# A change to a kernel

A Trainium2 kernel in raw Bass. Each change is traced through the code before it is run; then its result is given, and at the end why.

## The inputs

From the reference program:

~~~python
kernel_name = 'mk_flamingo_gated_d2_seqx_r4_4ac92a'
~~~

The reference program's inputs, by name, type and shape:

~~~text
x: float32 [8, 256, 256]
ctx_1024: float32 [8, 120, 256]
mask_Bx1xS2_bk0: bool [8, 1, 120]
mask_SxS2_fk0: float32 [256, 120]
mask_BxS2_bf0: bool [8, 120]
g_xattn: float32 [2]
g_ffn: float32 [2]
L0_xattn_Wq: float32 [256, 256]
L0_xattn_bq: float32 [256]
L0_xattn_Wk: float32 [256, 256]
L0_xattn_bk: float32 [256]
L0_xattn_Wv: float32 [256, 256]
L0_xattn_bv: float32 [256]
L0_xattn_Wo: float32 [256, 256]
L0_xattn_bo: float32 [256]
L0_ffn_Wq: float32 [16, 64, 256]
L0_ffn_Wk: float32 [16, 64, 256]
L0_ffn_Wv: float32 [8, 64, 256]
L0_ffn_Ws: float32 [16, 8, 256]
L0_ffn_Wd: float32 [16, 8, 256]
L0_ffn_Wo: float32 [8, 256, 64]
L1_xattn_W_q: float32 [256, 256]
L1_xattn_b_q: float32 [256]
L1_xattn_W_k: float32 [256, 256]
L1_xattn_b_k: float32 [256]
L1_xattn_W_v: float32 [256, 256]
L1_xattn_b_v: float32 [256]
L1_xattn_W_o: float32 [256, 256]
L1_xattn_b_o: float32 [256]
L1_ffn_Wg: float32 [256, 12]
L1_ffn_Wup: float32 [12, 256, 1024]
L1_ffn_bup: float32 [12, 1024]
L1_ffn_Wdown: float32 [12, 1024, 256]
L1_ffn_bdown: float32 [12, 256]
~~~

## The kernel

This version passes the check below. Parts that the changes do not touch are left out, as marked.

~~~python
from contextlib import ExitStack
import numpy as np
import concourse.bass as bass
from concourse import mybir
from concourse.alu_op_type import AluOpType as ALU
ACT = mybir.ActivationFunctionType
AX_X = mybir.AxisListType.X
F32 = mybir.dt.float32
F16 = mybir.dt.float16
BF16 = mybir.dt.bfloat16
I32 = mybir.dt.int32
U8 = mybir.dt.uint8
P = 128
SPLIT = 64.0
UNSPLIT = 1.0 / SPLIT ** 2
# ... lines 16 to 21 left out
B, SQ, D = 8, 256, 256
SK = 120
H = 16
DK = D // H
DH = 64
# ... lines 27 to 29 left out
TPB = SQ // P
C = D // P
class Chain:
    def __init__(self, eng, sem, per=0, turn=0):
        self.eng, self.sem, self.base, self.per, self.n = eng, sem, turn * per, per, 0
# ... lines 35 to 44 left out
def bcast_mid(ap, n):
    return ap.unsqueeze(1).to_broadcast([ap.shape[0], n, ap.shape[1]])
def matmul3(pe, out, terms):
    last = None
    for n, (lhs, rhs) in enumerate(terms):
        pe.matmul(out, lhs[0], rhs[0], start=(n == 0), stop=False)
        pe.matmul(out, lhs[0], rhs[1], start=False, stop=False)
        last = pe.matmul(out, lhs[1], rhs[0], start=False, stop=(n == len(terms) - 1))
    return last
# ... lines 54 to 76 left out
SETUP_BANKS = 4
STRAIGHT_AFTER = 11
def setup_stage(nc, a, s):
    with ExitStack() as ctx:
# ... lines 81 to 88 left out
        rows = sb("bias_rows", [8, P])
# ... lines 90 to 92 left out
        ps = ctx.enter_context(nc.psum_tensor("setup_psum", [P, SETUP_BANKS + 1, 512], F32))
# ... lines 94 to 130 left out
        def _(act):
# ... lines 132 to 140 left out
            for g, (_, dst, _) in enumerate(groups):
                act.wait_ge(transposed, g + 1)
                act.activation(flat(dst[0]), ps[:, g % SETUP_BANKS, :], ACT.Copy, scale=SPLIT).then_inc(hi_made, 1)
                if g == STRAIGHT_AFTER:
                    act.wait_ge(w_loaded[6], 64)
                    for n in range(4):
                        act.activation(s.w0[n][:, 0], raw0[n][:], ACT.Copy, scale=SPLIT).then_inc(act_step, 1)
                    act.wait_ge(w_loaded[7], 16)
                    act.activation(s.wg[:, 0], rawwg[:], ACT.Copy, scale=SPLIT).then_inc(act_step, 1)
# ... lines 150 to 152 left out
        def _(pool):
# ... lines 154 to 162 left out
            chain(pool.iota(s.row[:], [[0, 1]], base=0, channel_multiplier=1))
            b2 = lambda k: a[k].rearrange("(m p) -> m p", p=P)
            for n, k in enumerate(("L0_xattn_bq", "L0_xattn_bk", "L1_xattn_b_q", "L1_xattn_b_k")):
                pool.dma_start(rows[2 * n:2 * n + 2, :], b2(k)).then_inc(small_loaded, 16)
            row = lambda k: a[k].rearrange("(o n) -> o n", o=1)
            for n, k in enumerate(("L0_xattn_bv", "L1_xattn_b_v")):
                pool.dma_start(s.bv[:, n, :], row(k).partition_broadcast(P)).then_inc(small_loaded, 16)
            for n, k in enumerate(("L0_xattn_bo", "L1_xattn_b_o")):
                pool.dma_start(s.bo[:, n, :], row(k).partition_broadcast(P)).then_inc(small_loaded, 16)
            pool.dma_start(gates[:, 0:2], row("g_xattn").partition_broadcast(P)).then_inc(small_loaded, 16)
            pool.dma_start(gates[:, 2:4], row("g_ffn").partition_broadcast(P)).then_inc(small_loaded, 16)
# ... lines 174 to 177 left out
        def _(pe):
            pe.wait_ge(ident_made, 1)
            for g, (src, _, load) in enumerate(groups):
# ... lines 181 to 183 left out
                for j in range(4):
                    last = pe.transpose(ps[:, g % SETUP_BANKS, j * P:(j + 1) * P], src[j], s.ident[:])
                last.then_inc(transposed, 1)
            pe.wait_ge(small_loaded, 16 * SMALL_LOADS)
            pe.transpose(ps[:, SETUP_BANKS, 0:8], rows[:], s.ident[0:8, 0:8])
            pe.transpose(ps[:, SETUP_BANKS, 8:8 + E1 * 8], rowsu[:], s.ident[0:E1 * 8, 0:E1 * 8]).then_inc(transposed, 1)
        @block.vector
        def _(dve):
# ... lines 192 to 194 left out
            for g, (_, dst, _) in enumerate(groups):
# ... lines 196 to 200 left out
                dve.scalar_tensor_tensor(flat(dst[1]), ps[:, g % SETUP_BANKS, :], SPLIT, flat(dst[0]),
                                         ALU.mult, ALU.subtract).then_inc(bank_done, 1)
                if g == STRAIGHT_AFTER + 1:
                    for n in range(4):
                        dve.wait_ge(act_step, n + 1)
                        dve.scalar_tensor_tensor(s.w0[n][:, 1], raw0[n][:], SPLIT, s.w0[n][:, 0], ALU.mult, ALU.subtract)
                    dve.wait_ge(act_step, 5)
                    dve.scalar_tensor_tensor(s.wg[:, 1], rawwg[:], SPLIT, s.wg[:, 0], ALU.mult, ALU.subtract)
            dve.wait_ge(transposed, len(groups) + 1)
            both = lambda ap: ap.rearrange("p (l w m) -> p l w m", l=2, w=2)
            for w, scale in enumerate((1.0, DK ** -0.5)):
                dve.tensor_scalar(both(s.bqk[:])[:, :, w], both(ps[:, SETUP_BANKS, 0:8])[:, :, w], scale, None, ALU.mult)
            dve.tensor_reduce(s.odd_of[:], s.head_of[:].rearrange("p (j i) -> p i j", i=2), AX_X, ALU.add)
# ... lines 214 to 223 stand in the diff
                limb = bf16_part(left)
                left -= limb
                chain(dve.tensor_scalar(s.limb[:, n:n + 1], s.row_f[:], float(n), limb, ALU.is_equal, ALU.mult))
            chain(dve.tensor_reduce(s.first[:], s.limb[:], AX_X, ALU.add))
            dve.tensor_copy(s.mask_w[:, 1], s.first[:].to_broadcast([P, P]))
# ... lines 229 to 234 left out
            for n in range(2):
                dve.tensor_scalar(s.bv[:, n, :], s.bv[:, n, :], SPLIT, None, ALU.mult)
                chain(dve.tensor_scalar(s.bo16[:, n, 0], s.bo[:, n, :], SPLIT, None, ALU.mult))
                dve.scalar_tensor_tensor(s.bo16[:, n, 1], s.bo[:, n, :], SPLIT, s.bo16[:, n, 0], ALU.mult, ALU.subtract)
# ... lines 239 to 259 left out
ROWS32 = 32
HG = 4
BACK = 2 * TPB
def xattn_stage(nc, a, s, layer):
    t = f"x{layer}_"
    w = (s.w0, s.w1)[layer]
    with ExitStack() as ctx:
# ... lines 267 to 275 left out
        qt = two("qt", [P, 2, C, SQ], F16)
# ... lines 277 to 280 left out
        mb = two("mb", [P, SK], BF16)
        keep = two("keep", [P, SK])
        live = two("live", [P, 1])
        mx = two("mx", [P, HG])
        pr = two("pr", [P, HG, SK])
        pt = two("pt", [SK, 2, HG, P], F16)
# ... lines 287 to 290 left out
        ps = ctx.enter_context(nc.psum_tensor(t + "ps", [P, 8, 512], F32))
        front, back = ps[:, 0, :], ps[:, 1, :]
        S = lambda u: ps[:, 2 + u % 2, 0:HG * SK].rearrange("p (h k) -> p h k", h=HG)
        PT = lambda u: ps[0:SK, 4 + u % 2, :].rearrange("p (h q) -> p h q", h=HG)
        O = lambda ti: ps[:, 6 + ti, 0:H * (DK + 1)].rearrange("p (h d) -> p h d", h=H)
# ... lines 296 to 303 left out
        s_ready = sem("s_ready")
        s_max = sem("s_max")
# ... lines 306 to 310 left out
        o_done = sem("o_done")
# ... lines 312 to 315 left out
        rows_zeroed = sem("rows_zeroed") if layer == 1 else None
        step = sem("step")
        block = ctx.enter_context(nc.Block())
        def earlier(b, u, lag, do):
            if u >= lag and b < B:
                do(b, u - lag)
            elif u < lag and b >= 1:
                do(b - 1, u - lag + XA_UNITS)
# ... lines 324 to 346 left out
        def _(act):
            def evacuate(b, j):
                par = b % 2
                act.wait_ge(front_ready, XA_FRONT * b + j + 1)
                if j == XN_T:
                    ins = act.activation(xt[par][:, 0].rearrange("p c q -> p (c q)"), front, ACT.Copy, scale=SPLIT)
                elif j == CTX_T:
                    ins = act.activation(ct[par][:, 0].rearrange("p c k -> p (c k)"), front[:, 0:C * SK], ACT.Copy, scale=SPLIT)
                elif j == Q_T:
                    for to in (qf[par], qt[par][:, 0]):
                        for m in range(C):
                            ins = act.activation(to[:, m, :], front[:, m * SQ:(m + 1) * SQ], ACT.Identity,
                                                 bias=s.bqk[:, 4 * layer + m:4 * layer + m + 1], scale=UNSPLIT)
                else:
                    for m in range(C):
                        ins = act.activation(kf[par][:, m, :], front[:, m * SK:(m + 1) * SK], ACT.Identity,
                                             bias=s.bqk[:, 4 * layer + 2 + m:4 * layer + 3 + m], scale=UNSPLIT / DK ** 0.5)
                ins.then_inc(act_front, 1)
            def spread_keys(b):
                par = b % 2
                act.wait_ge(front_done, XA_FRONT_CREDIT + XA_FRONT * b + K_T + 1)
                for i in range(2):
                    ins = act.activation(km[par][:].rearrange("p l m h k -> p (l m) h k")[:, :, i, :],
                                         ks[par][:].rearrange("p l m k -> p (l m) k"), ACT.Copy, scale=s.odd_of[:, i:i + 1])
                ins.then_inc(km_ready, 1)
            def exps(b, u):
                n = XA_UNITS * b + u
                act.wait_ge(s_max, n + 1)
                if n >= 2:
                    act.wait_ge(pt_ready, n - 1)
                for h in range(HG):
                    ins = act.activation(pr[u % 2][:, h, :], S(u)[:, h, :], ACT.Exp, bias=mx[u % 2][:, h:h + 1])
                ins.then_inc(p_ready, 1)
            def pt_part(b, u):
# ... lines 381 to 384 left out
                act.activation(pt[u % 2][:, 0], PT(u), ACT.Copy, scale=SPLIT).then_inc(pt_hi, 1)
            def back_hi(b, ti):
                act.wait_ge(back_ready, BACK * b + 2 * ti + 1)
                act.activation(cnt[:, ti, 0], back[:, 0:D].rearrange("p (c q) -> p c q", c=C),
                               ACT.Copy).then_inc(act_back, 1)
# ... lines 390 to 392 left out
            for b in range(B + 1):
                for u in range(XA_UNITS):
                    earlier(b, u, XA_LAG - 1, pt_part)
# ... lines 396 to 407 left out
        def _(pe):
            pair = lambda ap, c, lo, n: tuple(ap[:, hl, c, lo:lo + n] for hl in range(2))
            def project(b, j):
# ... lines 411 to 418 left out
                elif j == CTX_T:
# ... lines 420 to 423 left out
                elif j == V_:
# ... lines 425 to 431 left out
            def score(b, u):
                n, par = XA_UNITS * b + u, b % 2
                if u == 0:
                    pe.wait_ge(km_ready, b + 1)
                    pe.wait_ge(mask_ready, b + 1)
                if n >= 2:
                    pe.wait_ge(p_ready, n - 1)
                ti, r = u // 4, u % 4
                rows = slice(ROWS32 * r, ROWS32 * r + ROWS32)
                first = True
                if layer == 1:
# ... lines 443 to 449 stand in the diff
                                         km[par][rows, kl, m, :, :], start=False, stop=(m == C - 1 and n == 2))
                last.then_inc(s_ready, 1)
            def transposes(b, u):
                n = XA_UNITS * b + u
# ... lines 454 to 456 left out
                for h in range(HG):
                    last = pe.transpose(PT(u)[:, h, :], pr[u % 2][:, h, :], s.ident[:])
                last.then_inc(pt_ready, 1)
            def times_v(b, u):
                ti = u // 4
                if u % 4 == 0 and b >= 1:
                    pe.wait_ge(o_done, TPB * (b - 1) + ti + 1)
# ... lines 464 to 466 left out
                for h, head in enumerate(heads(u)):
                    last = matmul3(pe, O(ti)[:, head, :],
                                   [(tuple(pt[u % 2][:, hl, h, :] for hl in range(2)),
                                     tuple(va[b % 2][:, hl, head, :] for hl in range(2)))])
                last.then_inc(pv_done, 1)
            def back_transposes(b, ti):
                if BACK * b + 2 * ti >= 1:
                    pe.wait_ge(back_done, BACK * b + 2 * ti)
                pe.wait_ge(o_done, TPB * b + ti + 1)
# ... lines 476 to 478 left out
            def back_product(b, ti):
                pe.wait_ge(back_done, BACK * b + 2 * ti + 1)
                for hl in range(2):
                    pe.matmul(back[:, 0:D], s.e16[:], s.bo16[:, layer, hl, :], start=(hl == 0), stop=False)
                for c in range(C):
                    for n, (cl, wl) in enumerate(((0, 0), (0, 1), (1, 0))):
# ... lines 485 to 490 left out
            score(0, 0)
            score(0, 1)
            for b in range(B + 1):
                for u in range(XA_UNITS):
                    earlier(b, u, 1, transposes)
                    earlier(b, u, XA_LAG, times_v)
# ... lines 497 to 507 left out
                    if b < B and u + 2 < XA_UNITS:
                        score(b, u + 2)
                    elif b < B - 1 and u + 2 >= XA_UNITS:
                        score(b + 1, u + 2 - XA_UNITS)
        @block.vector
        def _(dve):
# ... lines 514 to 517 left out
            def normalised_x(b):
                for ti in range(TPB):
                    tile = TPB * b + ti
                    ins = dve.tensor_scalar(xn[b % 2][:, ti, :], s.x[:, tile, :], s.mv[:, tile, 0:1], s.rstd[:, tile:tile + 1],
                                            ALU.subtract, ALU.mult)
                ins.then_inc(xn_ready, 1)
            def masks(b):
                par = b % 2
                dve.wait_ge(loaded[par], 32 * (b // 2 + 1))
                dve.tensor_copy(mb[par][:], m_in[par][:]).then_inc(mask_ready, 1)
# ... lines 528 to 535 left out
            def evacuate(b, j):
# ... lines 537 to 548 left out
                elif j == Q_T:
                    dve.tensor_tensor(qt[par][:, 1], qf[par][:], qt[par][:, 0], ALU.subtract).then_inc(front_done, 1)
# ... lines 551 to 564 left out
            def maxima(b, u):
                n = XA_UNITS * b + u
                dve.wait_ge(s_ready, n + 1)
                if n >= 2:
                    dve.wait_ge(p_ready, n - 1)
                dve.tensor_reduce(mx[u % 2][:], S(u), AX_X, ALU.max, negate=True).then_inc(s_max, 1)
# ... lines 571 to 574 left out
            def normalise(b, ti):
                dve.wait_ge(pv_done, XA_UNITS * b + 4 * ti + 4)
                if b >= 1:
                    dve.wait_ge(back_ready, BACK * (b - 1) + 2 * ti + 1)
                chain(dve.reciprocal(rs[:, ti, :], O(ti)[:, :, DK]))
                if layer == 0:
                    chain(dve.tensor_scalar(rs[:, ti, :], rs[:, ti, :], live[b % 2][:], None, ALU.mult))
                dve.tensor_tensor(cn[:, ti, :].rearrange("p (h d) -> p h d", h=H), O(ti)[:, :, 0:DK],
                                  bcast(rs[:, ti, :], DK), ALU.mult).then_inc(o_done, 1)
# ... lines 584 to 629 left out
FF_AT = {what: j for j, what in enumerate(FF_ORDER)}
# ... lines 631 to 634 left out
def bank_uses():
# ... lines 636 to 645 left out
    return {use: n for n, use in enumerate(uses)}
# ... lines 647 to 649 left out
HIGH = {use: n for n, use in enumerate(HIGHS)}
LOW = {use: n for n, use in enumerate(use for use in USE if use[1][0] in LOW_KINDS)}
# ... lines 652 to 656 left out
VW = DH + 1
SPREAD = 4
# ... lines 659 to 661 left out
def ffn_stage(nc, a, s):
    t = "f_"
    pv_d = nc.dram_tensor("expert_values", (SQ, E0, 2 * DH), F16).ap()
    mix_d = nc.dram_tensor("value_mix", (SQ, E0, 2 * H), F16).ap()
    v_d = nc.dram_tensor("head_values", (SQ, H, 2 * VW), F16).ap()
    at_d = nc.dram_tensor("head_outputs", (SQ, H, 2 * DH), F16).ap()
    mask_d = [nc.dram_tensor(f"output_mask{i}", (SQ, H, 2 * E0), F16).ap() for i in range(2)]
    with ExitStack() as ctx:
# ... lines 670 to 674 left out
        qt = two("qt", [P, 2, H // 2, SQ], F16)
        kt = two("kt", [P, 2, H // 2, SQ], F16)
# ... lines 677 to 684 left out
        pv_row = sb("pv_row", [P, TPB, E0, 2 * DH], F16)
        pv_in_t = sb("pv_in_t", [P, GROUPS, 2 * DH], F16)
# ... lines 687 to 689 left out
        v_row = sb("v_row", [P, GROUPS, 2, 2 * VW], F16)
        vh = two("vh", [P, TPB, H, 2 * VW], F16)
        nb = two("nb", [P, TPB])
        pr = two("pr", [P, TPB, SQ])
        pt = two("pt", [P, 2, TPB, TPB, P], F16)
        rs = two("rs", [P, 2 * TPB])
        at = sb("at", [P, TPB, H8, 2, DH])
        at_row = sb("at_row", [P, TPB, H, 2 * DH], F16)
        at_in_t = sb("at_in_t", [P, GROUPS, 2, 2 * DH], F16)
        mask_row = sb("mask_row", [P, TPB, H8, 2, E0, 2], F16)
        mask_in_t = sb("mask_in_t", [P, GROUPS * 2 * E0, 2], F16)
        spread_z = sb("spread_z", [P, GROUPS, 2, E0, TG], F16)
# ... lines 702 to 710 stand in the diff
        low_done = sem("low_done")
        x_done, z_done, out_done = sem("x_done"), sem("z_done"), sem("out_done")
        gates_ready = sem("gates_ready")
        mix_hi, rows_made = sem("mix_hi"), sem("rows_made")
        pv_out, pv_in = sem("pv_out"), sem("pv_in")
# ... lines 716 to 721 left out
        s_ready = sem("s_ready")
        s_max = sem("s_max")
        p_ready = sem("p_ready")
        pt_ready = sem("pt_ready")
        pt_hi = sem("pt_hi")
        pt_done = sem("pt_done")
        pv_done = sem("pv_done")
        rs_done, o_done = sem("rs_done"), sem("o_done")
# ... lines 730 to 740 stand in the diff
                return pv_row[:, r, :, 0:DH], pv_row[:, r, :, DH:2 * DH], 1.0 / SPLIT
            if what == F_Q:
                return qt[b % 2][:, 0, 2 * r:2 * r + 2, :], qt[b % 2][:, 1, 2 * r:2 * r + 2, :], UNSPLIT
            if what == F_K:
                return kt[b % 2][:, 0, 2 * r:2 * r + 2, :], kt[b % 2][:, 1, 2 * r:2 * r + 2, :], UNSPLIT / DH ** 0.5
            rows = v_row[:, SPREAD * r:SPREAD * r + SPREAD].rearrange("p g x c -> p (g x) c")
            return rows[:, :, 0:DH], rows[:, :, VW:VW + DH], 1.0 / SPLIT
        @block.sync
        def _(sp):
# ... lines 750 to 781 left out
            def head_values(b, par, ti):
                tiles = slice(ti * GT, ti * GT + GT)
# ... lines 784 to 799 left out
            def heads_back(b, ti):
                tiles = slice(ti * GT, ti * GT + GT)
# ... lines 802 to 833 left out
        def _(pool):
# ... lines 835 to 841 left out
            chain(pool.memset(v_row[:, :, :, DH:DH + 1], 1.0))
            chain(pool.memset(v_row[:, :, :, VW + DH:VW + DH + 1], 0.0))
            def rows(b):
# ... lines 845 to 850 left out
                for ti in range(TPB):
                    for x in range(2):
                        pool.tensor_copy(mask_row[:, ti, :, x],
                                         sel[:, ti, 1, x * H8:x * H8 + H8, :].unsqueeze(3).to_broadcast([P, H8, E0, 2]))
                pool.wait_ge(mix_hi, b + 1)
                pool.tensor_tensor(mix_row[:, :, :, 1, :], by_e, mix_row[:, :, :, 0, :], ALU.subtract).then_inc(rows_made, 1)
            for b in range(B):
                rows(b)
        @block.scalar
        def _(act):
            def pt_part(b, h):
# ... lines 862 to 865 left out
                act.activation(pt[h % 2][:, 0].rearrange("p c t q -> p (c t q)"), PT(h), ACT.Copy,
                               scale=SPLIT).then_inc(pt_hi, 1)
            def high(b, j):
# ... lines 869 to 872 left out
                if what == F_XN:
                    ins = act.activation(xt[b % 2][:, 0].rearrange("p c q -> p (c q)"), front, ACT.Copy, scale=SPLIT)
                elif what == F_GATES:
                    act.activation(g[:].rearrange("p a e -> p (a e)"), front, ACT.Copy, scale=UNSPLIT)
                    act.activation(mix[:], front.rearrange("p (t v h e) -> p t v h e", t=TPB, v=2, h=H)[:, :, 0],
                                   ACT.Exp, scale=-UNSPLIT).then_inc(act_high, 1)
                    return
                else:
# ... lines 881 to 885 left out
                    ins = act.activation(to, front.rearrange("p (a c) -> p a c", a=to.shape[1]), ACT.Copy, scale=scale)
                ins.then_inc(act_high, 1)
            def exps(b, h):
                n = H * b + h
                act.wait_ge(s_max, n + 1)
# ... lines 891 to 897 stand in the diff
                act.wait_ge(rs_done, H // 2 * b + hp + 1)
# ... lines 899 to 905 stand in the diff
                act.wait_ge(o_done, H // 2 * (b + 1))
                if b >= 1:
                    act.wait_ge(at_out[ti], 16 * b)
                act.activation(at_row[:, ti, :, 0:DH], at[:, ti].rearrange("p h x d -> p (h x) d"), ACT.Copy).then_inc(at_hi, 1)
            def back_hi(b, ti):
                use = b, (F_Z, ti)
                act.wait_ge(front_ready, USE[use] + 1)
                act.activation(zt[:, 0].rearrange("p c q -> p (c q)"), bank(use), ACT.Copy).then_inc(act_high, 1)
# ... lines 914 to 916 left out
            for b in range(B + 1):
                for h in range(H):
                    earlier(b, h, FF_LAG - 1, pt_part)
# ... lines 920 to 922 left out
                    for ti in range(TPB):
                        if b >= 1 and h == SPLIT_STEPS[ti]:
                            back_hi(b - 1, ti)
                        if b >= 1 and h == HEADS_STEPS[ti]:
# ... lines 927 to 952 stand in the diff
                if n >= 2:
                    pe.wait_ge(pt_done, n - 1)
                for c in range(TPB):
                    for ti in range(TPB):
                        at_ = (c * TPB + ti) * P
                        last = pe.transpose(PT(h)[:, at_:at_ + P], pr[h % 2][:, ti, c * P:(c + 1) * P], s.ident[:])
                last.then_inc(pt_ready, 1)
            def times_v(b, h):
                if h == 0:
# ... lines 962 to 973 stand in the diff
            def bank_left(use):
                b, (what, r) = use
                if what == F_XN:
                    pe.wait_ge(x_done, b + 1)
                elif what == F_GATES:
                    pe.wait_ge(act_high, HIGH[use] + 1)
                elif what == F_Z:
                    pe.wait_ge(z_done, TPB * b + r + 1)
                elif what == F_OUT:
# ... lines 983 to 989 left out
            def project(b, j):
# ... lines 991 to 1003 left out
                elif what == F_GATES:
# ... lines 1005 to 1008 left out
                elif what == F_PV:
                    for c in range(C):
                        for n, (xl, wl) in enumerate(((0, 0), (0, 1), (1, 0))):
                            last = pe.matmul(front, xt[par][:, xl, c, r * P:r * P + P], s.fv[:, wl, c, :],
                                             start=(c + n == 0), stop=(c == C - 1 and n == 2))
                elif what == F_MIXV:
                    for n in range(2 * SPREAD):
                        gl, x = n // 2, n % 2
                        last = matmul3(pe, front[:, n * DH:(n + 1) * DH],
                                       [(tuple(spread_v[r % 2][:, gl, 2 * hl + x].rearrange("p t h -> p (t h)") for hl in range(2)),
                                         tuple(pv_in_t[:, SPREAD * r + gl, hl * DH:hl * DH + DH] for hl in range(2)))])
# ... lines 1020 to 1025 left out
            def mixed_back(b, ti):
# ... lines 1027 to 1030 left out
                for gl in range(GT):
                    gi = ti * GT + gl
                    for x in range(2):
                        for hl in range(2):
                            for odd in range(2):
                                last = pe.matmul(z[odd * DH:odd * DH + DH, :, gl * TG:gl * TG + TG],
                                                 at_in_t[:, gi, x, hl * DH:hl * DH + DH], spread_z[:, gi, x, odd::2, :],
                                                 start=(x + hl == 0), stop=(x + hl == 2))
                last.then_inc(front_ready, 1)
            def back_product(b, ti):
                out = open_bank((b, (F_OUT, ti)))
                pe.wait_ge(z_done, TPB * b + ti + 1)
                matmul3(pe, out[:, 0:D],
                        [(tuple(zt[:, hl, ec, :] for hl in range(2)), tuple(s.fo[:, hl, ec, :] for hl in range(2)))
# ... lines 1045 to 1062 stand in the diff
                        if b >= 1 and h == PRODUCT_STEPS[ti]:
                            back_product(b - 1, ti)
        @block.vector
        def _(dve):
            chain = Chain(dve, step)
            def gate_choice(part):
                chosen = sel[:].rearrange("p t v h e -> p (t v h) e")
                ranks = bcast_mid(rank16[:], TPB * GATES)
                if part == 0:
                    chain(dve.tensor_scalar(mix[:], mix[:], 1.0, None, ALU.add))
                    chain(dve.reciprocal(mix[:], mix[:]))
                    chain(dve.tensor_reduce(top[:], g[:], AX_X, ALU.max))
                elif part == 1:
                    chain(dve.tensor_tensor(hit[:], g[:], bcast(top[:], E0), ALU.is_equal))
                    chain(dve.tensor_tensor(hit[:], hit[:], ranks, ALU.mult))
                    chain(dve.tensor_reduce(top_rank[:], hit[:], AX_X, ALU.max))
                elif part == 2:
                    chain(dve.tensor_tensor(chosen, hit[:], bcast(top_rank[:], E0), ALU.is_equal))
                    chain(dve.scalar_tensor_tensor(g[:], chosen, MASKED, g[:], ALU.mult, ALU.add))
                elif part == 3:
                    chain(dve.tensor_reduce(top[:], g[:], AX_X, ALU.max))
                    chain(dve.tensor_tensor(hit[:], g[:], bcast(top[:], E0), ALU.is_equal))
                    chain(dve.tensor_tensor(hit[:], hit[:], ranks, ALU.mult))
                else:
                    chain(dve.tensor_reduce(top_rank[:], hit[:], AX_X, ALU.max))
                    chain(dve.tensor_tensor(hit[:], hit[:], bcast(top_rank[:], E0), ALU.is_equal))
                    chain(dve.tensor_tensor(chosen, chosen, hit[:], ALU.add))
                    dve.scalar_tensor_tensor(mix[:], mix[:], SPLIT, sel[:, :, 0], ALU.mult, ALU.mult).then_inc(gates_ready, 1)
            def low_x(b):
                use = b, (F_XN, 0)
                dve.wait_ge(act_high, HIGH[use] + 1)
                dve.scalar_tensor_tensor(xt[b % 2][:, 1].rearrange("p c q -> p (c q)"), bank(use), SPLIT,
# ... lines 1095 to 1105 left out
            def normalised_x(b):
                for ti in range(TPB):
                    tile = TPB * b + ti
                    ins = dve.tensor_scalar(xn[:, ti, :], s.x[:, tile, :], s.mv[:, tile, 0:1], s.rstd[:, tile:tile + 1],
                                            ALU.subtract, ALU.mult)
                ins.then_inc(xn_ready, 1)
            def spread_values(b, r):
# ... lines 1113 to 1116 left out
                elif b >= 1:
                    dve.wait_ge(front_ready, USE[b - 1, (F_MIXV, r + 2)] + 1)
                n = SPREAD * 4
                dve.tensor_tensor(spread_v[r % 2][:].rearrange("p g l t h -> p (g l) t h"),
                                  mix_in_t[:, SPREAD * r:SPREAD * r + SPREAD].rearrange("p g l h -> p (g l) h")
                                  .unsqueeze(2).to_broadcast([P, n, TG, H8]),
                                  same[:].unsqueeze(1).to_broadcast([P, n, TG, H8]), ALU.mult).then_inc(v_spread, 1)
            def spread_masks(b, ti):
# ... lines 1125 to 1129 left out
                dve.tensor_tensor(spread_z[:, ti * GT:ti * GT + GT].rearrange("p g x e (t d) -> p (g x e) t d", d=2),
                                  mask_in_t[:, ti * n:ti * n + n, :].unsqueeze(2).to_broadcast([P, n, TG // 2, 2]),
                                  same_t[:].rearrange("p (t d) -> p t d", d=2).unsqueeze(1).to_broadcast([P, n, TG // 2, 2]),
                                  ALU.mult).then_inc(z_spread, 1)
            def heads_lo(b, ti):
                dve.wait_ge(at_hi, TPB * b + ti + 1)
                dve.tensor_tensor(at_row[:, ti, :, DH:2 * DH], at[:, ti].rearrange("p h x d -> p (h x) d"),
                                  at_row[:, ti, :, 0:DH], ALU.subtract).then_inc(at_rows, 1)
            def maxima(b, h):
                n = H * b + h
# ... lines 1140 to 1146 stand in the diff
                                         pt[h % 2][:, 0].rearrange("p c t q -> p (c t q)"),
                                         ALU.mult, ALU.subtract).then_inc(pt_done, 1)
            def reciprocals(b, hp):
# ... lines 1150 to 1156 stand in the diff
                dve.tensor_tensor(zt[:, 1].rearrange("p c q -> p (c q)"), bank(use),
                                  zt[:, 0].rearrange("p c q -> p (c q)"), ALU.subtract).then_inc(z_done, 1)
            def update(b, ti):
                use, tile = (b, (F_OUT, ti)), TPB * b + ti
                dve.wait_ge(front_ready, USE[use] + 1)
# ... lines 1162 to 1177 left out
                    spread_values(0, VALUE_STEPS.index(j + 1))
            for b in range(B + 1):
                for h in range(H):
                    if b < B:
                        maxima(b, h)
# ... lines 1183 to 1199 stand in the diff
                                heads_lo(b - 1, ti)
                            if h == MASK_STEPS[ti]:
                                spread_masks(b - 1, ti)
                            if h == SPLIT_STEPS[ti]:
                                back_lo(b - 1, ti)
# ... lines 1205 to 1209 left out
                        if h in GATE_STEPS:
                            gate_choice(GATE_STEPS.index(h))
                        if h in VALUE_STEPS:
                            spread_values(b + 1, VALUE_STEPS.index(h))
            rsqrt_all(dve, Chain(dve, s.stage_step, RSQRT_LINKS, 1), s)
GATE_STEPS = [2, 3, 4, 5, 6]
VALUE_STEPS = [10, 11, 12, 13]
HEADS_STEPS = [4, 4]
MASK_STEPS = [7, 8]
M = HID // P
BT = TPB * P
NB = (TOP1 * TILES * P + E1 * (BT - 1)) // BT
CHOICES = TOP1 * TILES
UP_PAIRS = M // 2
LAST_TURN = (NB - 4) // 2
TOKENS = TILES * P
META = 1 + E1
WIDE = 272
RING = 6
# ... lines 1229 to 1247 left out
def moe_stage(nc, a, s, out):
    t = "m_"
    rows_in = s.rows_in
    with ExitStack() as ctx:
# ... lines 1252 to 1257 left out
        with ExitStack() as work:
# ... lines 1259 to 1264 left out
            ps = work.enter_context(nc.psum_tensor(t + "ps", [P, 8, 512], F32))
# ... lines 1266 to 1268 left out
            route(nc, s, t, sem, ps, xt, xg, rows_in, row_of, expert_of, weights, ident16, out)
            run_experts(nc, s, t, sem, work, ps, xg, xt, rows_in, row_of, ident16, out, weights)
def gather_rows(pool, j, sem, xg, rows_in, row_of):
    for ti in range(TPB):
# ... lines 1273 to 1275 left out
class ExpertWeights:
# ... lines 1277 to 1284 left out
    def load_up(self, sp, j, par, turn=0, first=False):
        e = sp.value_load(self.expert_of[0:1, bass.ds(j, 1)], min_val=0, max_val=E1 - 1)
        if not first:
# ... lines 1288 to 1290 left out
    def load_down(self, sp, j, par, turn=0, first=False):
# ... lines 1292 to 1296 left out
    def split_up_hi(self, act, j, par, turn, first=False):
# ... lines 1298 to 1300 left out
        act.activation(self.us[par][:, 0], self.uraw[par][:], ACT.Copy, scale=SPLIT).then_inc(self.up_hi, 1)
    def split_down_hi(self, act, j, par, turn, first=False):
# ... lines 1303 to 1305 left out
        act.activation(self.dsp[par][:, 0], self.draw[par][:], ACT.Copy, scale=SPLIT).then_inc(self.down_hi, 1)
    def split_up_lo(self, dve, j, par, turn=0):
# ... lines 1308 to 1312 left out
    def split_down_lo(self, dve, j, par, turn=0):
# ... lines 1314 to 1316 left out
def route(nc, s, t, sem, ps, xt, xg, rows_in, row_of, expert_of, weights, ident16, out):
# ... lines 1318 to 1330 left out
    with ExitStack() as prep:
# ... lines 1332 to 1343 left out
        before, ones = sb("before", [P, P], F16), sb("ones", [P, P], F16)
# ... lines 1345 to 1400 left out
        def _(act):
            def high_part(k):
                act.wait_ge(xn_ready, k + 1)
                act.activation(limbs[:, TPB * k:TPB * k + TPB, 0, :], xf[k % 2], ACT.Copy, scale=SPLIT).then_inc(xn_hi, 1)
            high_part(0)
            for k in range(B):
# ... lines 1407 to 1411 left out
                act.activation(xt[k % 2][:].rearrange("p l c q -> p (l c q)"), tr(k), ACT.Copy).then_inc(tr_done, 1)
            act.wait_ge(shifted, 1)
            act.activation(work[:], work[:], ACT.Exp).then_inc(cw_exp, 1)
            for q in range(TILES // 4):
                act.wait_ge(cwt_ready, q + 1)
                act.activation(cwt[:, q * 512:(q + 1) * 512], CW_T(q), ACT.Copy).then_inc(cwt_done, 1)
# ... lines 1418 to 1421 left out
        def _(pe):
# ... lines 1423 to 1430 left out
            for k in range(B):
# ... lines 1432 to 1434 left out
                for hl in range(2):
                    for c in range(C):
                        for ti in range(TPB):
                            at = (hl * C + c) * SQ + ti * P
# ... lines 1439 to 1479 left out
        def _(dve):
# ... lines 1481 to 1483 left out
            for k in range(B):
                if k >= 2:
                    dve.wait_ge(xn_split, k - 1)
                for ti in range(TPB):
                    tile = TPB * k + ti
                    ins = dve.tensor_scalar(xf[k % 2][:, ti, :], s.x[:, tile, :], s.mv[:, tile, 0:1],
                                            s.rstd[:, tile:tile + 1], ALU.subtract, ALU.mult)
                ins.then_inc(xn_ready, 1)
# ... lines 1492 to 1558 left out
def run_experts(nc, s, t, sem, ctx, ps, xg, xt, rows_in, row_of, ident16, out, weights):
# ... lines 1560 to 1576 left out
    U = lambda q: ps[:, q, :].rearrange("p (m k) -> p m k", m=2)
# ... lines 1578 to 1606 left out
        for par in range(2):
            pool.wait_ge(y_added[par], 32 * ((NB + 1 - par) // 2))
    @block.scalar
    def _(act):
# ... lines 1611 to 1613 left out
        def rows_part(j, par, turn):
            act.wait_ge(turned, 2 + j + 1)
            act.activation(xt[par][:].rearrange("p l c q -> p (l c q)"), T, ACT.Copy).then_inc(xt_split, 1)
        def gelus(j, par, turn):
            for q in range(UP_PAIRS):
                act.wait_ge(u_ready, UP_PAIRS * (j + 2) + q + 1)
                act.wait_ge(h_done, UP_PAIRS * j + q + 1)
                for m in range(2):
                    ins = act.activation(hf[:, q, m, :], U(q)[:, m, :], ACT.Gelu, bias=weights.bue[par][:, 2 * q + m:2 * q + m + 1],
                                         scale=UNSPLIT)
                ins.then_inc(h_gelu, 1)
# ... lines 1625 to 1634 left out
    def _(pe):
# ... lines 1636 to 1638 left out
        def turn_rows(j, par, turn):
# ... lines 1640 to 1642 left out
            rows = xg[j % RING][:].bitcast(F16)
            for hl in range(2):
                for c in range(C):
                    for ti in range(TPB):
                        at = (hl * C + c) * BT + ti * P
# ... lines 1648 to 1659 left out
        def down(j, par, turn):
            pe.wait_ge(h_done, UP_PAIRS * (j + 2))
            pe.wait_ge(down_split, 2 + j + 1)
            for ti in range(TPB):
                pe.wait_ge(y_done, TPB * j + ti + 1)
                matmul3(pe, Y(ti),
                        [(tuple(hs[par][:, hl, m, ti * P:(ti + 1) * P] for hl in range(2)),
                          tuple(weights.dsp[par][:, hl, m, :] for hl in range(2))) for m in range(M)]).then_inc(y_ready, 1)
# ... lines 1668 to 1677 left out
    def _(dve):
# ... lines 1679 to 1682 left out
        def hidden(j, par, turn):
            for q in range(UP_PAIRS):
# ... lines 1685 to 1688 left out
                dve.tensor_scalar(hs[par][:, 0, 2 * q:2 * q + 2, :], hf[:, q], SPLIT, None, ALU.mult).then_inc(h_hi, 1)
# ... lines 1690 to 1727 left out
        s.row, s.row_f, s.first, s.limb = sb("row", [P, 1], I32), sb("row_f", [P, 1]), sb("first", [P, 1]), sb("limb", [P, 3])
        s.e16 = sb("e16", [P, P], F16)
        s.mask_w = sb("mask_w", [P, 2, P], BF16)
# ... lines 1731 to 1785 left out
~~~

## The check

Each version is built for the chip and then run in the instruction-level simulator with its race detector on. The run must end, and the outputs must be finite and agree with the reference within bounds. A version can fail by a data race, a semaphore race, a deadlock, NaN or inf, wrong values, a read of memory that it has not written, or a refusal by the build. The simulator fills memory that was never written with NaN and refuses most reads of bytes that still belong to an earlier tile.

## Change 1, to the kernel above

~~~diff
--- before.py
+++ after.py
@@ -214,10 +214,10 @@
             dve.tensor_copy(s.bup[:], ps[:, SETUP_BANKS, 8:8 + E1 * 8].rearrange("p (e m) -> p e m", e=E1))
             dve.wait_ge(act_step, 6)
             dve.wait_ge(pool_step, 5)
-            chain(dve.tensor_scalar(s.row[:], s.row[:], ROWS32 - 1, None, ALU.bitwise_and))
+            chain(dve.tensor_scalar(s.row[:], s.row[:], P - 1, None, ALU.bitwise_and))
             chain(dve.tensor_copy(s.row_f[:], s.row[:]))
             chain(dve.tensor_scalar(s.first[:], s.row_f[:], 0.0, None, ALU.is_equal))
-            dve.tensor_scalar(s.e16[:], s.first[:].to_broadcast([P, P]), SPLIT / 4, None, ALU.mult)
+            dve.tensor_scalar(s.e16[:], s.first[:].to_broadcast([P, P]), SPLIT, None, ALU.mult)
             chain(dve.tensor_scalar(s.mask_w[:, 0], s.first[:].to_broadcast([P, P]), MASKED, None, ALU.mult))
             left = NEG
             for n in range(3):
@@ -443,7 +443,7 @@
                     for limb in range(3):
                         pe.matmul(S(u), s.ident_b[:], bcast_mid(s.causal_b[:, ti, limb, :], HG), start=first, stop=False)
                         first = False
-                pe.matmul(S(u), s.mask_w[rows, layer, :], bcast_mid(mb[par][rows, :], HG), start=first, stop=False)
+                pe.matmul(S(u), s.mask_w[:, layer, :], bcast_mid(mb[par][:], HG), start=first, stop=False)
                 for m in range(C):
                     for n, (ql, kl) in enumerate(((0, 0), (0, 1), (1, 0))):
                         last = pe.matmul(S(u)[:, 2 * m:2 * m + 2, :], qt[par][rows, ql, m, ti * P:ti * P + P],
@@ -702,9 +702,9 @@
         zt = sb("zt", [P, 2, E0 // 2, P], F16)
         ps = ctx.enter_context(nc.psum_tensor(t + "ps", [P, 8, 512], F32))
         bank = lambda use: ps[:, USE[use] % 2, :]
-        S = lambda h: ps[:, 2 + h % 2, :].rearrange("p (t k) -> p t k", t=TPB)
-        PT = lambda h: ps[:, 4 + h % 2, :]
-        O = lambda h: ps[:, 6 + (h // 2) % 2, 0:4 * VW].rearrange("p (h t d) -> p h t d", h=2, t=TPB)
+        S = lambda n: ps[:, 2 + n % 3, :].rearrange("p (t k) -> p t k", t=TPB)
+        PT = lambda h: ps[:, 5 + h % 2, :]
+        O = ps[:, 7, 0:4 * VW].rearrange("p (h t d) -> p h t d", h=2, t=TPB)
         xn_ready = sem("xn_ready")
         front_ready = sem("front_ready")
         act_high = sem("act_high")
@@ -730,11 +730,11 @@
         made = sem("made")
         step = sem("step")
         block = ctx.enter_context(nc.Block())
-        def earlier(b, h, lag, do):
+        def earlier(b, h, lag, do, per=H):
             if h >= lag and b < B:
                 do(b, h - lag)
             elif h < lag and b >= 1:
-                do(b - 1, h - lag + H)
+                do(b - 1, h - lag + per)
         def parts_of(use):
             b, (what, r) = use
             if what == F_PV:
@@ -891,7 +891,7 @@
                 if n >= 2:
                     act.wait_ge(pt_ready, n - 1)
                 for ti in range(TPB):
-                    ins = act.activation(pr[h % 2][:, ti, :], S(h)[:, ti, :], ACT.Exp, bias=nb[h % 2][:, ti:ti + 1])
+                    ins = act.activation(pr[h % 2][:, ti, :], S(n)[:, ti, :], ACT.Exp, bias=nb[h % 2][:, ti:ti + 1])
                 ins.then_inc(p_ready, 1)
             def normalise(b, hp):
                 h = 2 * hp
@@ -899,7 +899,7 @@
                 for i in range(2):
                     h8, x = at_head(h + i)
                     for ti in range(TPB):
-                        ins = act.activation(at[:, ti, h8, x, :], O(h)[:, i, ti, 0:DH], ACT.Copy,
+                        ins = act.activation(at[:, ti, h8, x, :], O[:, i, ti, 0:DH], ACT.Copy,
                                              scale=rs[hp % 2][:, 2 * i + ti:2 * i + ti + 1])
                 ins.then_inc(o_done, 1)
             def heads_hi(b, ti):
@@ -927,26 +927,24 @@
                             heads_hi(b - 1, ti)
                     if b < B:
                         exps(b, h)
-                    if h % 2 == 1:
-                        if h >= 5 and b < B:
-                            normalise(b, (h - 5) // 2)
-                        elif h < 5 and b >= 1:
-                            normalise(b - 1, (h - 5) // 2 + H // 2)
+                    if h % 2 == 0:
+                        earlier(b, h // 2, 2, normalise, H // 2)
         @block.tensor
         def _(pe):
             pair = lambda ap, c, lo, n: tuple(ap[:, hl, c, lo:lo + n] for hl in range(2))
-            def score(b, h):
+            def score_pair(b, h):
                 n, par = H * b + h, b % 2
                 if h % 4 == 0:
                     pe.wait_ge(low_done, LOW[b, (F_K, h // 4)] + 1)
                 if n >= 2:
                     pe.wait_ge(p_ready, n - 1)
-                rows = slice(DH * (h % 2), DH * (h % 2) + DH)
+                rows = [slice(DH * odd, DH * odd + DH) for odd in range(2)]
                 for ti in range(TPB):
-                    last = matmul3(pe, S(h)[:, ti, :],
-                                   [(tuple(qt[par][rows, hl, h // 2, ti * P:ti * P + P] for hl in range(2)),
-                                     tuple(kt[par][rows, hl, h // 2, :] for hl in range(2)))])
-                last.then_inc(s_ready, 1)
+                    for limb, (ql, kl) in enumerate(((0, 0), (0, 1), (1, 0))):
+                        for odd in range(2):
+                            last = pe.matmul(S(n + odd)[:, ti, :], qt[par][rows[odd], ql, h // 2, ti * P:ti * P + P],
+                                             kt[par][rows[odd], kl, h // 2, :], start=(limb == 0), stop=(limb == 2))
+                last.then_inc(s_ready, 2)
             def transposes(b, h):
                 n = H * b + h
                 pe.wait_ge(p_ready, n + 1)
@@ -962,12 +960,12 @@
                     for ti in range(TPB):
                         pe.wait_ge(v_in[ti], 16 * (b + 1))
                 pair_no = H // 2 * b + h // 2
-                if h % 2 == 0 and pair_no >= 2:
-                    pe.wait_ge(o_done, pair_no - 1)
+                if h % 2 == 0 and pair_no >= 1:
+                    pe.wait_ge(o_done, pair_no)
                 pe.wait_ge(pt_done, H * b + h + 1)
                 row = 2 * at_head(h)[0] + at_head(h)[1]
                 for ti in range(TPB):
-                    last = matmul3(pe, O(h)[:, h % 2, ti, :],
+                    last = matmul3(pe, O[:, h % 2, ti, :],
                                    [(tuple(pt[h % 2][:, hl, c, ti, :] for hl in range(2)),
                                      tuple(vh[b % 2][:, c, row, hl * VW:hl * VW + VW] for hl in range(2))) for c in range(TPB)])
                 last.then_inc(pv_done, 1)
@@ -1045,18 +1043,18 @@
                          for ec in range(E0 // 2)]).then_inc(front_ready, 1)
             for j in range(FF_FRONT):
                 project(0, j)
-            score(0, 0)
-            score(0, 1)
+            score_pair(0, 0)
             for b in range(B + 1):
                 for h in range(H):
+                    if h % 2 == 1 and b < B:
+                        if h + 1 < H:
+                            score_pair(b, h + 1)
+                        elif b < B - 1:
+                            score_pair(b + 1, 0)
                     earlier(b, h, 1, transposes)
                     earlier(b, h, FF_LAG, times_v)
                     if b < B - 1:
                         project(b + 1, h)
-                    if b < B and h + 2 < H:
-                        score(b, h + 2)
-                    elif b < B - 1 and h + 2 >= H:
-                        score(b + 1, h + 2 - H)
                     for ti in range(TPB):
                         if b >= 1 and h == MIX_STEPS[ti]:
                             mixed_back(b - 1, ti)
@@ -1140,7 +1138,7 @@
                 dve.wait_ge(s_ready, n + 1)
                 if n >= 2:
                     dve.wait_ge(p_ready, n - 1)
-                dve.tensor_reduce(nb[h % 2][:], S(h), AX_X, ALU.max, negate=True).then_inc(s_max, 1)
+                dve.tensor_reduce(nb[h % 2][:], S(n), AX_X, ALU.max, negate=True).then_inc(s_max, 1)
             def pt_part(b, h):
                 dve.wait_ge(pt_hi, H * b + h + 1)
                 dve.scalar_tensor_tensor(pt[h % 2][:, 1].rearrange("p c t q -> p (c t q)"), PT(h), SPLIT,
@@ -1150,7 +1148,7 @@
                 h = 2 * hp
                 dve.wait_ge(pv_done, H * b + h + 2)
                 r = rs[hp % 2][:].rearrange("p (h t) -> p h t", h=2)
-                dve.reciprocal(r, O(h)[:, :, :, DH]).then_inc(rs_done, 1)
+                dve.reciprocal(r, O[:, :, :, DH]).then_inc(rs_done, 1)
             def back_lo(b, ti):
                 use = b, (F_Z, ti)
                 dve.wait_ge(act_high, HIGH[use] + 1)
@@ -1183,17 +1181,14 @@
                     if h == 0 and b < B - 1:
                         normalised_x(b + 1)
                     earlier(b, h, FF_LAG - 1, pt_part)
-                    if h % 2 == 1:
-                        if h >= 5 and b < B:
-                            reciprocals(b, (h - 5) // 2)
-                        elif h < 5 and b >= 1:
-                            reciprocals(b - 1, (h - 5) // 2 + H // 2)
                     if h == 0 and b < B:
                         low(b, FF_FRONT - 1)
                     if h >= 1 and b < B - 1:
                         if h == 1:
                             low_x(b + 1)
                         low(b + 1, h - 1)
+                    if h % 2 == 0:
+                        earlier(b, h // 2, 2, reciprocals, H // 2)
                     if b >= 1:
                         for ti in range(TPB):
                             if h == HEADS_STEPS[ti]:
~~~

### Trace

1. The hunks in order.
 - Setup: `s.row` is masked with 127 instead of 31; `s.e16` is scaled by 64 instead of 16. Touches `s.row`, `s.row_f`, `s.first`, `s.limb`, `s.mask_w`, `s.e16`.
 - `score` in cross-attention: the mask matmul takes all 128 rows of `s.mask_w` and `mb`.
 - FFN PSUM: `S` takes banks 2 to 4 by n%3, `PT` banks 5 and 6, `O` bank 7 alone.
 - `earlier` gains `per=H`.
 - `exps`, `normalise`, `maxima`, `reciprocals`: new bank names.
 - ACT and DVE: normalise and reciprocals move to even steps with a lag of two pairs; reciprocals moves behind `low`.
 - PE: `score_pair` interleaves two heads, `s_ready` rises by 2, and pairs are issued at the start of odd steps.
 - `times_v`: waits `o_done` for `pair_no` instead of `pair_no - 1`.

2. Setup constants. Is the one-hot still what its users need? `s.row` comes from `iota` with channel multiplier 1, so 0..127; the AND with 127 leaves it unchanged. `is_equal 0.0` gives 1 at partition 0 only. `e16` then has row 0 = 64. In `back_product` the product over K=128 is 64·bo16[0]; before it was 4 rows·16·bo16. `s.bo` is loaded with `partition_broadcast(P)`, so all rows are equal and the sums agree. 64 is exact in fp16.

3. Limbs. `s.limb[:, n]` holds limb n at row n only; the reduce puts limbs 0, 1, 2 in rows 0, 1, 2 of `s.first`, and zeros in the other 125 rows. `mask_w[:, 1]` copies that; `mask_w[:, 0]` is MASKED at row 0 only.

4. Mask matmul. The old form at r=0 used rows 0..31, where the same nonzeros stood; at r=1..3 it used copies at 32r. The new form always uses rows 0..2 of `mb`. Units u=0 and u=4 have r=0 and already took exactly these rows for their heads, and the other units need the same key mask for other heads. Could a zero weight meet NaN in `mb`? `dve.tensor_copy(mb[par][:], m_in[par][:])` writes all 128 rows, and over r=0..3 all rows were already operands, so a NaN there would have spread before. `mask_ready` is awaited at u=0. The load of `m_in` is left out; the argument does not need it beyond this.

5. Row tiles in one bank. The mask matmul is now K=128 and the q·k matmuls that accumulate on it are K=32 at `rows`. The PSUM page of the Trainium skill warns of different row tiles of one tiling mode writing one bank together. Here the first one occupies all four row groups, so it shares its rows with every 32-row tile after it and is not a disjoint tile that could run beside them; the TensorE page of the Trainium skill gives matmuls in-order start and completion, with overlap coming from distinct row groups. In layer 1 the `s.ident_b` matmul has the same form in front of the same tiles. `start=first` still clears the bank once, since in layer 1 `first` is already False.

6. FFN banks. `bank` keeps 0 and 1; S has 2,3,4; PT has 5,6; O has 7. Eight in all, no overlap. O spans 4·65 = 260 fp32 of 512.

7. Does `score_pair` overwrite live scores? It writes n and n+1, n even. The tenants were n-3 and n-2. `pe.wait_ge(p_ready, n - 1)` means exps 0..n-2 are done. First trips: n=0 writes banks 2,3; n=2 writes banks 4,2, with p_ready ≥ 1, so head 0 has left bank 2; head 1 in bank 3 is untouched. n=16 (b=1): banks 3,4; wait 15, so heads 13 (bank 3) and 14 (bank 4) are done; head 15 is in bank 2. Last, n=126: banks 2,3; heads 123 and 124 are done by the wait for 125. Readers use `S(n)` with n=H·b+h in both `exps` and `maxima`, so 16%3=1 does no harm. `maxima` finished before exps through `s_max`.

8. Accumulation. For each ti, three limbs per head, start at limb 0, stop at limb 2; the two heads lie in different banks, so neither clears the other's bits. ti=1's start clears bits after ti=0 is complete; data stays. Rows 0..63 and 64..127 may run together, but into different banks, as the row-tile warning demands. The final matmul (ti=1, limb 2, odd=1) carries `s_ready` +2; in-order completion covers both banks.

9. `s_ready` counts. After pair n it is n+2. `maxima` waits n+1 for the even head and n+2 for the odd; neither can be met by the earlier pair, which ends at n. Is +2 legal? The overview of the Trainium skill lists an increment of 1 for compute semaphores as a constraint; nothing printed shows a refusal of a larger immediate, so a residual risk stays.

10. `low_done`. At h%4==0 the wait covers `F_K, h//4`, which fills head pairs 2r and 2r+1, that is heads 4r..4r+3. Pairs h=0 and 2 both lie inside.

11. Single O. `times_v` for pair p waits `o_done` ≥ p: normalise of pairs 0..p-1 is done, and each of those followed `rs_done`, so DVE's read of column DH is also over. p=1 waits 1; p=63 waits 63. `reciprocals` waits for both heads by H·b+h+2. For `rs[hp % 2]`, pv_done for pair hp implies normalise hp-1, so the slot's user hp-2 has finished.

12. `earlier(b, h // 2, 2, normalise, H // 2)`: h=4 gives pair 0, h=14 gives pair 5, h=0 and h=2 of the next b give pairs 6 and 7. At b=8, pairs 6 and 7 of batch 7 come at h=0 and 2, total 64. `heads_hi` at HEADS_STEPS 4 waits o_done 8·(b+1); pair 7 is issued at step 2, ahead of it on ACT.

13. Deadlock through the new wait? `FF_LAG` is left out. Try 3: PE step k runs head k-3. Recip and normalise at step 2p+2 serve pair p-1, whose last head 2p-1 is multiplied at PE step 2p+2. The next head 2p comes at PE step 2p+3 and needs that normalise. So, as far as this wait goes, ACT and DVE step k need PE step k at most, and PE step k needs step k-1 of them. `exps` comes before normalise, and `maxima`, `pt_part` and `low` before reciprocals, so nothing PE needs sits behind them. With lag 2 it is looser still.

14. Score issue. At odd h the pair h+1, h+2 starts the step and needs exps through h-1, ACT step h-1. For b=0, h=1: head 0. At h=15, pair (b+1,0) needs `low` for K group 0; the old code asked for it at step 14, so the new place is later. `maxima` for head h+1 runs at DVE step h+1, after PE step h. h=15 of the last batch issues none. All 128 heads are scored once.

15. PT and pr. `transposes` waits pt_done ≥ n-1, so head n-2 has left its PT bank; `pr[h % 2]` is guarded by pt_ready ≥ n-1 in `exps`; `nb` by p_ready ≥ n-1. No guard lost its wait.

16. Forecast. The riskiest new access is `times_v` writing the only O bank; `pe.wait_ge(o_done, pair_no)` closes it, and the step order of 13 closes the deadlock. Three-bank S closes by `p_ready`. What remains is the increment of 2 and the unseen lag. The version is expected to pass.

Verdict before the run: it passes the check (chance of passing: 86 in 100).

### Result

The version failed with a data race.

~~~text
RaceCondition: Single-core race (core 0)
WRITE(f_at) without proper synchronization with prior op READ(f_at) which is DVE instruction #597, but this WRITE is only synchronized with DVE instructions through #596.
Prior Instruction I-13249 : DVE TensorTensor wait:S[f_at_hi]>=1 out=[dt.float16@f_at_row_set+64:[[4096, 128], [128, 16], [1, 64]]] in=[dt.float32@f_at_set:[[2048, 128], [1, 1024]], dt.float16@f_at_row_set:[[4096, 128], [128, 16], [1, 64]]] op=AluOpType.subtract  update:S[f_at_rows]++1
Current Instruction I-5039 : ACT Activation wait:S[f_rs_done]>=9 out=[dt.float32@f_at_set:[[2048, 128], [1, 64]]] in=[dt.float32@f_ps_set+3584:[[4096, 128], [1, 64]], 0, dt.float32@f_rs0_set:[[4, 128], [1, 1]], 0] func=ActivationFunctionType.Copy 
~~~

## Trying a fix

The message sets the DVE subtract waiting `f_at_hi` >= 1, which is `heads_lo(0, 0)`, against an ACT copy into `f_at` waiting `f_rs_done` >= 9 = 8*1 + 0 + 1, which is `normalise(1, 0)`. `at` has one buffer. Before the change both `reciprocals(1, 0)` and `normalise(1, 0)` ran at step 5, behind `heads_lo` at step 4, so `rs_done` also covered the readers of `at`. The changed `if h % 2 == 0:` with `earlier(b, h // 2, 2, reciprocals, H // 2)` puts that reciprocal at step 4, ahead of the `HEADS_STEPS` loop: instruction #596 precedes reader #597. The first `normalise` of each batch from b=1 must wait for both `heads_lo` calls of the previous batch. `at_rows` counts them, TPB per batch; waiting there keeps the new step order and covers ti=1 too. Later pairs follow in ACT order.

~~~diff
--- before.py
+++ after.py
@@ -897,4 +897,6 @@
                 h = 2 * hp
                 act.wait_ge(rs_done, H // 2 * b + hp + 1)
+                if b >= 1 and hp == 0:
+                    act.wait_ge(at_rows, TPB * b)
                 for i in range(2):
                     h8, x = at_head(h + i)
~~~

`at_rows` at TPB*b means both `heads_lo` calls of batch b-1 have read `at`. Its next increment needs a `heads_hi` that ACT issues after this wait, so the count is not raced. The new risk is a deadlock: DVE reaches `heads_lo` in the same step 4, and needs from ACT only `heads_hi`, which precedes `normalise`. Left-out lines that relied on the old step order could still hide a second fault. A pass is likely. Chance of passing: 88 in 100.

The patched version passed the check.

The run confirms that the wait on `at_rows` removes the reported race and brings no deadlock in the simulator; the patched version was not run on a chip. The patch cures the fault: what it forbids is that `normalise(b, 0)` and the ACT work behind it start before the previous batch's `heads_lo` calls are done. Issuing `reciprocals` behind the `HEADS_STEPS` block would also put both reads ahead of the `rs_done` increment; that was not run. "needs from ACT only `heads_hi`" is false: `dve.wait_ge(pt_hi, H * b + h + 1)` comes earlier in that DVE step. ACT issues the `pt_part` that raises `pt_hi` at the start of its own step, ahead of `normalise`, so this wait does not close a cycle.

## Why change 1 failed

The message gives the deciding rule: ACT's write to `at` must be synchronised with DVE's earlier read of it. A semaphore proves only what precedes its increment. Before the change, the in-order DVE queue put both reads of `at` ahead of the `rs_done` increment that `normalise(b, 0)` waits for, so the count covered them without a wait of their own. A chip could subtract the old high half from the next batch's head output (not run).

The trace in hindsight. Step 12 fell short. It placed `heads_hi` at `HEADS_STEPS` 4 behind pair 7 on ACT and stopped there, though `heads_lo` runs at the same step on DVE and reads `at`. Step 11 checked the reuse of `O` and `rs` only, never that of `at`, which `normalise` writes.

Step 15's "No guard lost its wait" was false: the wait line stayed, but its count no longer covered the reads. Step 1 recorded the move behind `low` without noting that the `if h == HEADS_STEPS[ti]:` loop follows it.

The printed `at = sb("at", [P, TPB, H8, 2, DH])`, a single buffer, together with h=4 for `reciprocals(1, 0)` and `HEADS_STEPS = [4, 4]`, was enough to show the race.

Step 9's remaining doubt about the increment of 2 did not matter: the patched version keeps it and passed the check. Step 13's deadlock argument did not look at the reuse of `at`, so it could not reveal this. Its "nothing PE needs sits behind them" was also too broad: at h=8 `spread_masks`, whose `spread_z` feeds `mixed_back`, is issued behind the reciprocals, though no deadlock came of it. Step 16's list of what remained left out `at`.

To carry over. When a change moves an instruction that increments a semaphore, list every buffer whose reuse that semaphore guards, including reads that were covered only because they came earlier on the same engine, and check that each still precedes the increment or is ordered before the reuse by another wait.
